# A change to a kernel

A Trainium2 kernel in raw Bass. Each change is traced through the code before it is run; then its result is given, and at the end why.

## The inputs

From the reference program:

~~~python
kernel_name = 'mk_flamingo_gated_d4_seqx_r8_7a48c4'
~~~

The reference program's inputs, by name, type and shape:

~~~text
x: float32 [8, 128, 128]
ctx_1024: float32 [8, 77, 128]
mask_Bx1xS2_ik0: int32 [8, 1, 77]
mask_Bx1xSxS2_ik1: int32 [8, 1, 128, 77]
g_xattn: float32 [4]
g_ffn: float32 [4]
L0_xattn_Wu: float32 [128, 32]
L0_xattn_Wv: float32 [128, 32]
L0_ffn_gate_w: float32 [8, 128]
L0_ffn_wg: float32 [8, 128, 176]
L0_ffn_wu: float32 [8, 128, 176]
L0_ffn_wd: float32 [8, 176, 128]
L0_ffn_swg: float32 [128, 352]
L0_ffn_swu: float32 [128, 352]
L0_ffn_swd: float32 [352, 128]
L1_xattn_Wq: float32 [128, 128]
L1_xattn_bq: float32 [128]
L1_ffn_ln_g: float32 [128]
L1_ffn_ln_b: float32 [128]
L1_ffn_router_w: float32 [128, 8]
L1_ffn_up_W: float32 [8, 128, 512]
L1_ffn_up_b: float32 [8, 512]
L1_ffn_down_W: float32 [8, 512, 128]
L1_ffn_down_b: float32 [8, 128]
L1_ffn_spec0_W: float32 [2, 512, 512]
L1_ffn_spec0_b: float32 [2, 512]
L1_ffn_ln0_g: float32 [2, 512]
L1_ffn_ln0_b: float32 [2, 512]
L1_ffn_spec1a_W: float32 [2, 512, 256]
L1_ffn_spec1a_b: float32 [2, 256]
L1_ffn_spec1b_W: float32 [2, 256, 512]
L1_ffn_spec1b_b: float32 [2, 512]
L1_ffn_ln1_g: float32 [2, 512]
L1_ffn_ln1_b: float32 [2, 512]
L1_ffn_spec2_W: float32 [2, 512, 512]
L1_ffn_spec2_b: float32 [2, 512]
L2_xattn_W: float32 [128, 256]
L2_xattn_b: float32 [128]
L2_ffn_w_gate: float32 [352, 128]
L2_ffn_w_up: float32 [352, 128]
L2_ffn_w_down: float32 [128, 352]
L3_xattn_Wq: float32 [8, 8]
L3_xattn_Wk: float32 [8, 8]
L3_xattn_Wv: float32 [8, 8]
L3_xattn_Wo: float32 [128, 128]
L3_xattn_bo: float32 [128]
L3_ffn_router_w: float32 [128, 8]
L3_ffn_router_b: float32 [8]
L3_ffn_w1: float32 [8, 128, 512]
L3_ffn_b1: float32 [8, 512]
L3_ffn_w2: float32 [8, 512, 128]
L3_ffn_b2: float32 [8, 128]
~~~

## The kernel

This version passes the check below. Parts that the changes do not touch are left out, as marked.

~~~python
import numpy as np
import concourse.bass as bass
from concourse import mybir
from contextlib import ExitStack
B, S, D = 8, 128, 128
T = B * S
KC = 77
NH, DK = 16, 8
R0 = 32
E = 8
HALF = 512
TH = HALF // S
I0 = 176
F1, F2 = 512, 256
F3 = 512
I2 = 352
QB = 16
EPS = 1e-5
MASKED = -1.0e30
# ... lines 20 to 22 left out
RING = (0, 1, 2, 3, 6, 7)
# ... lines 24 to 32 left out
    at = dict(raw=0)
    def area(unit, kind, base, cols, rows=128):
        raw = at["raw"] if at["raw"] + cols <= RAWCOLS else 0
        at["raw"] = raw + cols
        areas.append(dict(unit=unit, kind=kind, base=base, cols=cols, rows=rows, raw=raw, n=len(areas)))
# ... lines 38 to 57 left out
        unit = {0: 0, 1: E0P, 3: E0P + E}[layer] + e
        return dict(kind=kind, layer=layer, e=e, h=h, i=i, unit=unit, **more)
    def strips(unit, kinds=None):
# ... lines 61 to 71 left out
    before = {0: strips(0) + strips(1), 1: strips(E0P), 3: strips(E0P + E) + strips(E0P + E + 1)}
# ... lines 73 to 81 left out
        first = [piece("wgt", layer, e, k, 0) for k in range(2)] if e == 0 and h == 0 else []
# ... lines 83 to 138 left out
    for layer in (0, 1, 3):
# ... lines 140 to 179 left out
def program(nc, a, out):
    fp32, fp32r = mybir.dt.float32, mybir.dt.float32r
    bf16, i32, u32 = mybir.dt.bfloat16, mybir.dt.int32, mybir.dt.uint32
    ALU, ACT, AX = mybir.AluOpType, mybir.ActivationFunctionType, mybir.AxisListType
    BEFORE, ORDER, READERS, SLOT_FREE, AREAS = plan()
    NRING = len(RING)
# ... lines 186 to 189 left out
        u, kind = r["unit"], r["kind"]
# ... lines 191 to 198 left out
        layer, e = (1, u - E0P) if u < E0P + E else (3, u - E0P - E)
# ... lines 200 to 218 left out
    with ctx:
        def sb(name, shape, dt=fp32):
            return ctx.enter_context(nc.sbuf_tensor(name, shape, dt))
        def sem(name):
            return ctx.enter_context(nc.semaphore(name))
        X = sb("X", [128, B, D])
        XN = sb("XN", [128, B, D])
        XT = sb("XT", [128, T])
        XTh = sb("XTh", [128, T], fp32r)
# ... lines 228 to 230 left out
        CT = sb("CT", [128, B * KC])
        V1 = sb("V1", [KC, B, NH * (DK + 1)])
        RAW = sb("RAW", [128, RAWCOLS])
# ... lines 234 to 243 left out
        G = sb("G", [128, 4, HALF])
        turned_at = nc.sbuf_base
        SN = sb("SN", [128, 2, 4 * HALF])
        XM = nc.alloc_sbuf_tensor_at("XM", [128, B, D], fp32, offset=turned_at)
# ... lines 248 to 253 left out
        ATT = over("ATT", 0, [128, 8 * HALF])
        ATT3 = over("ATT3", 1, [128, 8 * HALF])
        ATT2 = over("ATT2", 2, [128, 8 * HALF])
        QT = ATT[:, 0:T]
# ... lines 258 to 260 left out
        ON = ATT2[:, 2048:3072]
        TMP = ATT3[:, 0:D]
# ... lines 263 to 266 left out
        CSB = ATT2[:, 0:T]
        QA = ATT[:, 0:T]
        QC = ATT[:, 1024:2048]
# ... lines 270 to 276 stand in the diff
        ones = sb("ones", [1, 128])
# ... lines 278 to 284 left out
        GW0 = sb("GW0", [128, E])
        WQ1 = sb("WQ1", [128, D])
        BQ1 = sb("BQ1", [128, 1])
# ... lines 288 to 293 left out
        ROW = over("ROW", 3, [33, 4 * F1])
        ROWr = sb("ROWr", [33, 4 * F1], fp32r)
        DB1 = sb("DB1", [128, E])
        W2A = sb("W2A", [128, 2 * D])
        B2A = sb("B2A", [1, D])
        W2R = sb("W2R", [128, 3, 3, D])
        W2S = [sb("W2S0", [128, I2]), sb("W2S1", [128, I2])]
        W2Q = over("W2Q", 3, [128, 2 * I2 + 3 * D])
# ... lines 302 to 309 left out
        MI = nc.alloc_sbuf_tensor_at("MI", [128, B * KC], i32, offset=hidden_at + hidden_bytes + 4 * 2752)
        MB1 = sb("MB1", [128, B * KC], bf16)
        MB3 = nc.alloc_sbuf_tensor_at("MB3", [128, B * KC], bf16, offset=ctx_at + 4 * 10 * B * E)
        ANY = sb("ANY", [128, B])
        CS = sb("CS", [128, B])
        ST = sb("ST", [128, B, 6])
        MV = sb("MV", [128, B, 2])
        VE = sb("VE", [128, B])
        RSTD = sb("RSTD", [128, B])
        MHALF = sb("MHALF", [128, B])
        MX = sb("MX", [128, NH])
        RC = sb("RC", [128, NH])
# ... lines 322 to 324 left out
        YW = nc.alloc_sbuf_tensor_at("YW", [128, T], fp32, offset=ctx_at)
        RM = sb("RM", [128, 4, B])
# ... lines 327 to 333 stand in the diff
        pool_const, pool_step = sem("pool_const"), sem("pool_step")
# ... lines 335 to 341 stand in the diff
        a0_pt, a0_ptc, a0_o = sem("a0_pt"), sem("a0_ptc"), sem("a0_o")
        q_full, q_ready = sem("q_full"), sem("q_ready")
        v1_ready, k3_full, k3_ready, v3_full, v3_ready = (sem("v1_ready"), sem("k3_full"), sem("k3_ready"),
# ... lines 345 to 348 left out
        ont_full, ont_ready, wo_full = sem("ont_full"), sem("ont_ready"), sem("wo_full")
        max_done = sem("max_done")
        csb_ready, a2_full = sem("csb_ready"), sem("a2_full")
# ... lines 352 to 354 left out
        y0_full, y0_copied, y_turned = sem("y0_full"), sem("y0_copied"), sem("y_turned")
        y_added, x_done = sem("y_added"), sem("x_done")
        act_high = sem("act_high")
        ring_full, act_freed, dve_freed = sem("ring_full"), sem("act_freed"), sem("dve_freed")
        split_done, down_full, down_free = sem("split_done"), sem("down_full"), sem("down_free")
        tvar_ready, trstd_ready, norm_done = sem("tvar_ready"), sem("trstd_ready"), sem("norm_done")
        wq_ready, wq_full, wq_copied, xq_ready = sem("wq_ready"), sem("wq_full"), sem("wq_copied"), sem("xq_ready")
# ... lines 362 to 368 stand in the diff
        def unit_used(eng, unit):
            if unit < E0P:
                eng.wait_ge(y0_full, 2)
# ... lines 372 to 374 left out
        def reader(j):
            name, n = READERS[j]
            return {"act": act_freed, "dve": dve_freed, "split": split_done}[name], n
# ... lines 378 to 388 stand in the diff
            (LG1[:, 0:8], a["L1_ln0_g_cols"]), (LG1[:, 8:16], a["L1_ln1_g_cols"]),
            (LB1[:, 0:8], a["L1_ln0_b_cols"]), (LB1[:, 8:16], a["L1_ln1_b_cols"]),
            (DB1[:, :], a["L1_down_b_T"]), (B2A[:, :], a["L2_b_row"]),
            (WQK[:, :], a["L3_WqkvT_heads"]), (WO3[:, :], a["L3_Wo_T"]), (BO3[:, :], a["L3_bo_row"]),
# ... lines 393 to 401 stand in the diff
                k = min(128, I2 - 128 * c)
                LAYER2.append((W2R[0:k, m, c, :], a[name][128 * c:128 * c + k, :]))
        LAYER2.append((W2R[:, 2, :, :].rearrange("p c k -> p (c k)")[:, 0:I2], a["L2_ffn_w_down"]))
        SMALL_IN = 16 * len(SMALL)
        block = ctx.enter_context(nc.Block())
        @block.sync
        def _(sp):
# ... lines 409 to 412 left out
            for r in AREAS:
                if r["after_strip"]:
                    sp.wait_ge(lo_done, r["after_strip"])
                for c, n, src in area_loads(r):
                    dst = RAW[0:r["rows"], r["raw"] + c:r["raw"] + c + n]
# ... lines 418 to 426 stand in the diff
                                 a["mask_Bx1xSxS2_ik1"].rearrange("b o q k -> q (b o) k")).then_inc(mask3_in, 16)
            for h in range(2):
                sp.wait_ge(x_done, h + 1)
# ... lines 430 to 433 left out
        def _(pool):
            steps = [0]
            def step(ins):
                steps[0] += 1
                ins.then_inc(pool_step, 1)
                pool.wait_ge(pool_step, steps[0])
# ... lines 440 to 450 left out
            g.memset(MHALF[:, :], -0.5).then_inc(pool_const, 1)
            for e in range(E):
                last = g.memset(REV[:, :, e:e + 1], float(E - e))
# ... lines 454 to 461 stand in the diff
                hi, lo = weights(r, s["c0"], s["c1"])
                g.tensor_tensor(lo, RAW[0:r["rows"], r["raw"] + s["c0"]:r["raw"] + s["c1"]], hi.bitcast(fp32),
                                ALU.subtract).then_inc(lo_done, 1)
            def mixture(layer):
                for s in ORDER[layer]:
                    if s["kind"] == "split":
                        low_part(s)
                    elif s["kind"] in ("spec0", "spec1b"):
                        i = TH * s["h"] + s["i"]
                        pool.wait_ge(tvar_ready, s["norm"])
                        g.tensor_tensor(RSTD[:, i:i + 1], VE[:, i:i + 1], MHALF[:, 0:1], ALU.pow).then_inc(trstd_ready, 1)
                    elif s["kind"] == "down" and s["i"] == 3 and s["e"] > 0:
                        d = s["down"]
                        pool.wait_ge(down_free, d)
                        y = XT[:, s["h"] * HALF:(s["h"] + 1) * HALF]
                        if s["add"] > 1:
                            pool.wait_ge(y_added, s["add"] - 1)
                        g.tensor_tensor(y, y, YW[:, (d % 2) * HALF:(d % 2 + 1) * HALF], ALU.add).then_inc(y_added, 1)
            def prepare(layer):
                for s in BEFORE[layer]:
                    low_part(s)
# ... lines 483 to 493 left out
            step(g.memset(PICK[:, :], 0.0))
            for k in range(3):
# ... lines 496 to 501 stand in the diff
                          CTX[:, :, :].rearrange("k b (h d) -> k b h d", h=NH)).then_inc(v1_ready, 1)
# ... lines 503 to 518 left out
            mixture(3)
# ... lines 520 to 540 stand in the diff
                    if kind in ("split", "quantise", "down", "down0", "spec0", "spec1b"):
# ... lines 542 to 589 left out
            def attention(first, scale):
                g0 = first * NG
                for i in range(B * NG + EVAC_LAG):
# ... lines 593 to 597 left out
                    if i < B * NG:
                        act.wait_ge(sub_done, g + 1)
# ... lines 600 to 606 stand in the diff
                copy(CT[:, i * 4 * KC:(i + 1) * 4 * KC], PS[4 + i][:, 0:4 * KC]).then_inc(ct_ready, 1)
            turned(0)
# ... lines 609 to 625 left out
            mixture(0, 0)
            for i in range(2):
# ... lines 628 to 669 stand in the diff
                copy(ONT[:, i * HALF:(i + 1) * HALF], PS[i][:, :]).then_inc(ont_ready, 1)
            turned(7, split=True)
            mixture(2, 3)
        @block.vector
        def _(dve):
            v = nc.vector
            steps = [0]
            def step(ins):
                steps[0] += 1
                ins.then_inc(dve_step, 1)
            def settle():
                dve.wait_ge(dve_step, steps[0])
            def now(ins):
                step(ins)
# ... lines 684 to 704 stand in the diff
                r = s["area"]
                if s["strip"] == r["first"]:
# ... lines 707 to 711 left out
            def prepare(layer):
                for s in BEFORE[layer]:
                    high_part(s)
# ... lines 715 to 764 left out
            def mixture(n, layer):
# ... lines 766 to 794 left out
                for s in ORDER[layer]:
# ... lines 796 to 832 left out
                    elif kind in ("spec0", "spec1b"):
                        tile_stats(s)
                        late = [s]
                        if i == TH - 1:
                            for m in ready:
                                tile_scale(m)
                            ready, late = [s], []
                    elif kind == "down" and i == 3:
                        owed.append(s)
                    for m in ready:
# ... lines 843 to 856 stand in the diff
                    return PS[g % 3][:, 0:GH * KC].rearrange("p (h k) -> p h k", h=GH)
# ... lines 858 to 888 left out
                for i in range(B * NG + WEIGH_LAG):
# ... lines 890 to 895 left out
                    if g0 <= g < g0 + B * NG and g % NG == NG - 1:
                        evacuate(g)
# ... lines 898 to 905 stand in the diff
                per = lambda i: QS[p, i, 0:nb].rearrange("p (b o) -> p b o", o=1).to_broadcast([parts, nb, QB])
# ... lines 907 to 941 stand in the diff
            dve.wait_ge(tg_ready, 1)
            now(v.tensor_scalar(ANY[:, :], ANY[:, :], tg(1), None, ALU.mult))
# ... lines 944 to 954 stand in the diff
                v.tensor_tensor(SUB[:, i * 4 * KC:(i + 1) * 4 * KC].rearrange("p (b k) -> p b k", b=4),
                                PS[4 + i][:, 0:4 * KC].rearrange("p (b k) -> p b k", b=4),
                                MX[:, 4 * i:4 * i + 4].rearrange("p (b o) -> p b o", o=1).to_broadcast([128, 4, KC]),
                                ALU.subtract).then_inc(a0_sub, 1)
            dve.wait_ge(a0_exp, 2)
# ... lines 960 to 1033 stand in the diff
            def mm(o, l, r, start=True, stop=True):
                return t_.matmul(o, l, r, start=start, stop=stop)
# ... lines 1036 to 1039 left out
            def turn(k, src, ready):
                for h in range(2):
                    for t in range(TH):
                        i = TH * h + t
                        ready(i)
                        last = t_.transpose(PS[6 + h][:, t * S:(t + 1) * S], src(i), ident[:, :])
                    last.then_inc(xnt_full, 1)
            def normed(n, buf):
                return lambda i: buf[:, i, :], lambda i: pe.wait_ge(xn_ready, n * B + i + 1)
            def logits(n, w, k):
                for t in range(B):
                    if t % TH == 0:
# ... lines 1052 to 1062 stand in the diff
                        continue
# ... lines 1064 to 1067 left out
                    def use(kind):
                        r = area_of(u, kind)
                        if i == 0:
                            pe.wait_ge(lo_done, r["ready"])
# ... lines 1072 to 1078 stand in the diff
                            mm3(ring(j + m)[:, 0:2 * I0], xt, w, True, True).then_inc(ring_full, 1)
# ... lines 1080 to 1089 left out
                    elif kind == "down0":
# ... lines 1091 to 1096 left out
                        first, last = e == 0 and i == 0, e == E0P - 1 and i == 2
                        ins = mm3(PS[4 + h][:, :], w, cols(HID[s["buf"]], i * HALF, HALF, rows), first, last)
                        if last:
# ... lines 1100 to 1106 stand in the diff
                        r = use("inner")
                        o = ring(j)
                        for f in range(4):
                            if i == 0:
                                pe.wait_ge(split_done, hidden_ready(u, h, ("up",), f))
                            at = f * width + i * 128
# ... lines 1113 to 1214 left out
            pe.wait_ge(in_ctx, 16)
            for b in range(B):
                last = t_.transpose(PS[4 + b // 4][:, (b % 4) * KC:(b % 4 + 1) * KC], CTX[:, b, :], ident[0:KC, 0:KC])
# ... lines 1218 to 1224 stand in the diff
            for i in range(2):
# ... lines 1226 to 1244 left out
            mixture(0, 0, 0)
# ... lines 1246 to 1251 stand in the diff
            pe.wait_ge(v1_ready, 1)
            pe.wait_ge(q_ready, 2)
# ... lines 1254 to 1256 left out
            mixture(1, 1, 2)
# ... lines 1258 to 1313 stand in the diff
            for b in range(B):
# ... lines 1315 to 1320 stand in the diff
                mm(PS[i][:, :], BD3[:, 0, :], XT[:, i * HALF:(i + 1) * HALF]).then_inc(q_full, 1)
            pe.wait_ge(v3_ready, 2)
# ... lines 1323 to 1343 left out
GH = 4
NG = NH // GH
# ... lines 1346 to 1386 left out
~~~

## The check

Each version is built for the chip and then run in the instruction-level simulator with its race detector on. The run must end, and the outputs must be finite and agree with the reference within bounds. A version can fail by a data race, a semaphore race, a deadlock, NaN or inf, wrong values, a read of memory that it has not written, or a refusal by the build. The simulator fills memory that was never written with NaN and refuses most reads of bytes that still belong to an earlier tile. The race detector takes semaphore waits and drains, with what follows from them, as order. Queue order serves between TensorE's matmuls and transposes, except in the row-tile case below; on another engine it does not order a compute instruction's write after an earlier compute instruction's read, whatever the distance. It also counts as data races, when nothing orders them, two engines on one PSUM bank and 32-partition quadrant, reads included; two matmuls from different row tiles of one tiling mode into one bank and quadrant; and two Pool instructions in which different Q7 cores both read or both write the same 16 partitions, the cores being counted from each operand's start partition. A wait on an engine's compute instruction covers its earlier compute instructions. Most reads of SBUF or PSUM bytes last written under another tensor's name are refused, padding included.

## Change 1, to the kernel above

~~~diff
--- before.py
+++ after.py
@@ -270,7 +270,7 @@
         QD = ATT[:, 2048:3072]
         XQ = ATT2[:, 0:T]
         HG = ATT2[:, 1024:1024 + 2 * I2]
-        HQ = ATT2[:, 2048:2048 + 2 * I2]
+        HQ = ATT[:, 3072:3072 + 2 * I2]
         HQT = ATT3[:, 0:2 * 3 * S]
         ident = sb("ident", [128, 128])
         identb = sb("identb", [128, 128], bf16)
@@ -327,7 +327,8 @@
         WG = sb("WG", [128, B * E])
         QS = sb("QS", [128, 2, 64])
         PS = [ctx.enter_context(nc.psum_tensor(f"PS{i}", [128, HALF], fp32)) for i in range(8)]
-        in_x, in_ctx, in_small = sem("in_x"), sem("in_ctx"), sem("in_small")
+        in_x, in_ctx, in_first, in_small = sem("in_x"), sem("in_ctx"), sem("in_first"), sem("in_small")
+        in_rows = sem("in_rows")
         in_w2 = sem("in_w2")
         mask1_in, mask3_in = sem("mask1_in"), sem("mask3_in")
         loaded = [sem(f"loaded{r['n']}") for r in AREAS]
@@ -335,7 +336,8 @@
         dve_step, act_step = sem("dve_step"), sem("act_step")
         const_copied = sem("const_copied")
         var_ready, rstd_ready, xn_ready = sem("var_ready"), sem("rstd_ready"), sem("xn_ready")
-        xnt_full, xt_ready, xtl_ready = sem("xnt_full"), sem("xt_ready"), sem("xtl_ready")
+        xnt_full, xt_ready = sem("xnt_full"), sem("xt_ready")
+        xth_ready, xtl_ready = sem("xth_ready"), sem("xtl_ready")
         ctxt_full, ct_ready = sem("ctxt_full"), sem("ct_ready")
         tg_ready = sem("tg_ready")
         a0_up, a0_upc, a0_s, a0_sub, a0_exp = sem("a0_up"), sem("a0_upc"), sem("a0_s"), sem("a0_sub"), sem("a0_exp")
@@ -362,7 +364,7 @@
         f2_up, f2_silu, f2_q, f2_t, f2_tc, f2_down = (sem("f2_up"), sem("f2_silu"), sem("f2_q"), sem("f2_t"),
                                                       sem("f2_tc"), sem("f2_down"))
         f2_used = sem("f2_used")
-        row_ready = sem("row_ready")
+        row_ready, rowr_zero = sem("row_ready"), sem("rowr_zero")
         stored = sem("stored")
         def copied_out(g):
             return (pt_dve, g // NG + 1) if g % NG == NG - 1 else (pt_act, (NG - 1) * (g // NG) + g % NG + 1)
@@ -378,11 +380,14 @@
         def weights(r, c0, c1, rows=None):
             rows = r["rows"] if rows is None else rows
             return WH[0:rows, r["base"] + c0:r["base"] + c1], WL[0:rows, r["base"] + c0:r["base"] + c1]
-        SMALL = [
+        FIRST = [
             (Wu[:, :], a["L0_xattn_Wu"]), (Wv[:, :], a["L0_xattn_Wv"]),
             (GB[:, 0:4], a["g_xattn"].partition_broadcast(128)),
             (GB[:, 4:8], a["g_ffn"].partition_broadcast(128)),
-            (GW0[:, :], a["L0_gate_T"]), (WQ1[:, :], a["L1_Wq_T"]), (BQ1[:, :], a["L1_bq_col"]),
+            (GW0[:, :], a["L0_gate_T"]),
+        ]
+        SMALL = [
+            (WQ1[:, :], a["L1_Wq_T"]), (BQ1[:, :], a["L1_bq_col"]),
             (LNG[:, 0:1], a["L1_ln_g_col"]), (LNG[:, 1:2], a["L1_ln_b_col"]),
             (RW1[:, :], a["L1_ffn_router_w"]), (UB1[:, :], a["L1_up_b_cols"]),
             (SB1[:, 0:4], a["L1_spec1a_b_cols"]), (SB1[:, 4:12], a["L1_spec2_b_cols"]),
@@ -393,9 +398,10 @@
             (RW3[:, :], a["L3_ffn_router_w"]), (RB3[:, :], a["L3_ffn_router_b"].partition_broadcast(128)),
             (FB3[:, :], a["L3_b1_cols"]), (DB3[:, :], a["L3_b2_T"]),
         ]
+        ROWS = []
         for p in (0, 32):
-            SMALL.append((ROW[p:p + 1, 0:2 * F1], a["L1_spec0_b_row"]))
-            SMALL.append((ROW[p:p + 1, 2 * F1:4 * F1], a["L1_spec1b_b_row"]))
+            ROWS.append((ROW[p:p + 1, 0:2 * F1], a["L1_spec0_b_row"]))
+            ROWS.append((ROW[p:p + 1, 2 * F1:4 * F1], a["L1_spec1b_b_row"]))
         LAYER2 = [(W2A[:, :], a["L2_W_T"])]
         for m, name in enumerate(("L2_ffn_w_gate", "L2_ffn_w_up")):
             for c in range(3):
@@ -418,9 +424,15 @@
                     if len(src.shape) == 3:
                         dst = dst.rearrange("p (c n) -> p c n", c=src.shape[1])
                     sp.dma_start(dst, src).then_inc(loaded[r["n"]], 16)
+                if r["unit"] == 1 and r["kind"] == "down_rest":
+                    for dst, src in SMALL:
+                        sp.dma_start(dst, src).then_inc(in_small, 16)
                 if r["unit"] == E0P and r["kind"] == "up":
                     for dst, src in LAYER2:
                         sp.dma_start(dst, src).then_inc(in_w2, 16)
+                    sp.wait_ge(y0_full, 2)
+                    for dst, src in ROWS:
+                        sp.dma_start(dst, src).then_inc(in_rows, 16)
                 if r["unit"] == E0P + E + 1 and r["kind"] == "down":
                     sp.wait_ge(down_full, LAST1["down"])
                     sp.dma_start(MI[:, :].rearrange("q (b k) -> q b k", b=B),
@@ -454,8 +466,10 @@
             last.then_inc(pool_const, 1)
             pool.wait_ge(pool_const, 6)
             def rstd(n):
-                pool.wait_ge(var_ready, n + 1)
-                g.tensor_tensor(RSTD[:, :], VE[:, :], MHALF[:, :], ALU.pow).then_inc(rstd_ready, 1)
+                for h in range(2):
+                    c = slice(TH * h, TH * h + TH)
+                    pool.wait_ge(var_ready, 2 * n + h + 1)
+                    g.tensor_tensor(RSTD[:, c], VE[:, c], MHALF[:, c], ALU.pow).then_inc(rstd_ready, 1)
             def low_part(s):
                 r = s["area"]
                 pool.wait_ge(hi_done, s["strip"])
@@ -496,6 +510,7 @@
                 step(g.affine_select(out=PICK[:, :], in_=PICK[:, :], compare_op=ALU.not_equal, fill=1.0,
                                      base=-32 * k, pattern=[[-1, E]], channel_multiplier=1))
             prepare(0)
+            g.memset(ROWr[:, :].bitcast(fp32), 0.0).then_inc(rowr_zero, 1)
             pool.wait_ge(in_ctx, 16)
             step(g.memset(V1[:, :, :], 1.0))
             g.tensor_copy(V1[:, :, :].rearrange("k b (h d) -> k b h d", h=NH)[:, :, :, 0:DK],
@@ -520,21 +535,20 @@
         @block.scalar
         def _(act):
             s = nc.scalar
-            for dst, src in SMALL:
-                act.dma_start(dst, src).then_inc(in_small, 16)
+            for dst, src in FIRST:
+                act.dma_start(dst, src).then_inc(in_first, 16)
             def copy(o, i):
                 return s.activation(o, i, ACT.Copy)
             def turned(k, split=False, affine=False):
                 for h in range(2):
                     act.wait_ge(xnt_full, 2 * k + h + 1)
                     c = slice(h * HALF, (h + 1) * HALF)
-                    dsts = [XT[:, c]] + ([XTh[:, c]] if split else [])
-                    for d in dsts:
+                    for d, ready in ((XT[:, c], xt_ready), (XTh[:, c], xth_ready))[0:1 + split]:
                         if affine:
                             last = s.activation(d, PS[6 + h][:, :], ACT.Identity, scale=LNG[:, 0:1], bias=LNG[:, 1:2])
                         else:
                             last = copy(d, PS[6 + h][:, :])
-                    last.then_inc(xt_ready, 1)
+                        last.then_inc(ready, 1)
             def mixture(n, layer):
                 for s_ in ORDER[layer]:
                     kind = s_["kind"]
@@ -600,7 +614,7 @@
                         if i >= 3:
                             act.wait_ge(pt_full, g - 2)
                         s.activation(group(PB, g), group(SUB, g), ACT.Exp, scale=scale).then_inc(exp_done, 1)
-            act.wait_ge(in_small, SMALL_IN)
+            act.wait_ge(in_first, 16 * len(FIRST))
             s.activation(TG[:, :], GB[:, :], ACT.Tanh).then_inc(tg_ready, 1)
             for i in range(2):
                 act.wait_ge(ctxt_full, i + 1)
@@ -628,42 +642,44 @@
                 act.wait_ge(y0_full, i + 1)
                 copy(XT[:, i * HALF:(i + 1) * HALF], PS[4 + i][:, :]).then_inc(y0_copied, 1)
             turned(2)
+            act.wait_ge(in_small, SMALL_IN)
             for i in range(2):
                 act.wait_ge(q_full, i + 1)
                 s.activation(QT[:, i * HALF:(i + 1) * HALF], PS[i][:, :], ACT.Identity, bias=BQ1[:, 0:1]).then_inc(q_ready, 1)
             attention(0, float(DK) ** -0.5)
             turned(3, split=True, affine=True)
             mixture(1, 1)
-            turned(4)
-            act.wait_ge(wq_full, 1)
-            copy(W2Q[:, 0:I2], PS[0][:, 0:I2])
-            copy(W2Q[:, I2:2 * I2], PS[1][:, 0:I2])
-            for c in range(3):
-                k = min(128, I2 - 128 * c)
-                last = copy(W2Q[0:k, 2 * I2 + c * D:2 * I2 + (c + 1) * D], PS[2][0:k, c * D:(c + 1) * D])
-            last.then_inc(wq_copied, 1)
-            turned(5)
-            for t in range(B):
-                act.wait_ge(f2_up, t + 1)
-                if t >= 2:
-                    act.wait_ge(f2_q, t - 1)
-                s.activation(HG[:, (t % 2) * I2:(t % 2 + 1) * I2], PS[2 * (t % 2)][:, 0:I2], ACT.Silu).then_inc(f2_silu, 1)
-                act.wait_ge(f2_t, t + 1)
-                copy(HQT[:, 3 * S * (t % 2):3 * S * (t % 2) + 2 * S], PS[4 + t % 2][:, 0:2 * S])
-                copy(HQT[0:I2 - 256, 3 * S * (t % 2) + 2 * S:3 * S * (t % 2 + 1)],
-                     PS[4 + t % 2][0:I2 - 256, 2 * S:3 * S]).then_inc(f2_tc, 1)
-            turned(6)
             for i in range(2):
                 act.wait_ge(k3_full, i + 1)
                 copy(K3T[:, i * 4 * KC:(i + 1) * 4 * KC], PS[2 + i][:, 0:4 * KC]).then_inc(k3_ready, 1)
-            for i in range(2):
-                act.wait_ge(q_full, i + 3)
-                copy(QT[:, i * HALF:(i + 1) * HALF], PS[i][:, :]).then_inc(q_ready, 1)
             for i in range(2):
                 act.wait_ge(v3_full, i + 1)
                 last = copy(V1[:, 4 * i:4 * i + 4, :].rearrange("k b (h d) -> k (b h) d", h=NH)[:, :, 0:DK],
                             PS[4 + i][0:KC, :].rearrange("k (n d) -> k n d", d=DK))
                 last.then_inc(v3_ready, 1)
+            act.wait_ge(wq_full, 1)
+            copy(W2Q[:, 0:I2], PS[2][:, 0:I2])
+            copy(W2Q[:, I2:2 * I2], PS[3][:, 0:I2])
+            for c in range(3):
+                k = min(128, I2 - 128 * c)
+                last = copy(W2Q[0:k, 2 * I2 + c * D:2 * I2 + (c + 1) * D], PS[4][0:k, c * D:(c + 1) * D])
+            last.then_inc(wq_copied, 1)
+            turned(4)
+            turned(5)
+            for p in range(B // 2):
+                for t in (2 * p, 2 * p + 1):
+                    m = t % 2
+                    act.wait_ge(f2_up, t + 1)
+                    s.activation(HG[:, m * I2:(m + 1) * I2], PS[2 * m][:, 0:I2], ACT.Silu).then_inc(f2_silu, 1)
+                for t in (2 * p, 2 * p + 1):
+                    m = 3 * S * (t % 2)
+                    act.wait_ge(f2_t, t + 1)
+                    copy(HQT[:, m:m + 2 * S], PS[4 + t % 2][:, 0:2 * S])
+                    copy(HQT[0:I2 - 256, m + 2 * S:m + 3 * S], PS[4 + t % 2][0:I2 - 256, 2 * S:3 * S]).then_inc(f2_tc, 1)
+            turned(6)
+            for i in range(2):
+                act.wait_ge(q_full, i + 3)
+                copy(QT[:, i * HALF:(i + 1) * HALF], PS[i][:, :]).then_inc(q_ready, 1)
             attention(B, float(D) ** -0.5)
             for i in range(2):
                 act.wait_ge(ont_full, i + 1)
@@ -684,21 +700,31 @@
                 settle()
             def tg(i):
                 return TG[:, i:i + 1]
-            def norm(n, src, dst):
-                for t in range(B):
+            def stats(n, h, src):
+                tiles = range(TH * h, TH * h + TH)
+                for t in tiles:
                     step(v.bn_stats(ST[:, t, :], src[:, t, :]))
                 settle()
-                for t in range(B):
+                for t in tiles:
                     step(v.bn_aggr(MV[:, t, :], ST[:, t, :]))
                 settle()
-                v.tensor_scalar(VE[:, :], MV[:, :, 1], EPS, None, ALU.add).then_inc(var_ready, 1)
-                dve.wait_ge(rstd_ready, n + 1)
-                for t in range(B):
+                c = slice(TH * h, TH * h + TH)
+                v.tensor_scalar(VE[:, c], MV[:, c, 1], EPS, None, ALU.add).then_inc(var_ready, 1)
+            def scaled(n, h, src, dst):
+                dve.wait_ge(rstd_ready, 2 * n + h + 1)
+                for t in range(TH * h, TH * h + TH):
                     v.tensor_scalar(dst[:, t, :], src[:, t, :], MV[:, t, 0:1], RSTD[:, t:t + 1],
                                     ALU.subtract, ALU.mult).then_inc(xn_ready, 1)
-            def low_of_xt(k, n):
+            def norm(n, src, dst, arrive=None):
                 for h in range(2):
-                    dve.wait_ge(xt_ready, 2 * k + h + 1)
+                    if arrive:
+                        arrive(h)
+                    stats(n, h, src)
+                for h in range(2):
+                    scaled(n, h, src, dst)
+            def low_of_xt(n):
+                for h in range(2):
+                    dve.wait_ge(xth_ready, 2 * n + h + 1)
                     c = slice(h * HALF, (h + 1) * HALF)
                     v.tensor_tensor(XTl[:, c], XT[:, c], XTh[:, c].bitcast(fp32), ALU.subtract).then_inc(xtl_ready, 1)
             def high_part(s):
@@ -843,14 +869,18 @@
                         tile_scale(m)
                 for s in owed:
                     weigh(s)
-            def summed(n, last=False):
-                for h in range(2):
+            def stream(h):
+                return X[:, TH * h:TH * h + TH, :].rearrange("p b d -> p (b d)")
+            def summed(n):
+                def arrive(h):
                     dve.wait_ge(y_turned, 2 * n + h + 1)
-                    xh = X[:, TH * h:TH * h + TH, :].rearrange("p b d -> p (b d)")
-                    v.tensor_tensor(xh, PS[6 + h][:, :], xh, ALU.add).then_inc(x_done if last else dve_step, 1)
-                    if not last:
-                        steps[0] += 1
-                settle()
+                    now(v.tensor_tensor(stream(h), PS[6 + h][:, :], stream(h), ALU.add))
+                return arrive
+            def gated(full, bank, gain):
+                def arrive(h):
+                    dve.wait_ge(full, h + 1)
+                    now(v.scalar_tensor_tensor(stream(h), PS[bank + h][:, :], gain, stream(h), ALU.mult, ALU.add))
+                return arrive
             def attention(first, layer):
                 g0 = first * NG
                 def bank(g):
@@ -898,8 +928,13 @@
                     g = g0 + i - WEIGH_LAG + 1
                     if g >= g0 and g % NG == NG - 1:
                         weighted(g // NG)
+                        if layer == 1 and g // NG - first == TH - 1:
+                            settle()
+                            stats(3, 0, X)
+                        if layer == 1 and g // NG == first:
+                            bias_rows()
                 settle()
-            def quantise(src, dst, n, parts=128, scratch=None):
+            def quantise(src, n, parts=128, scratch=None):
                 nb = n // QB
                 p = slice(0, parts)
                 blk = lambda x: x.rearrange("p (b k) -> p b k", k=QB)
@@ -907,35 +942,36 @@
                 now(v.tensor_reduce(QS[p, 0, 0:nb], blk(src), AX.X, ALU.max, apply_absolute_value=True))
                 now(v.tensor_scalar(QS[p, 0, 0:nb], QS[p, 0, 0:nb], 1.0 / 6.0, 1e-12, ALU.mult, ALU.max))
                 now(v.reciprocal(QS[p, 1, 0:nb], QS[p, 0, 0:nb]))
-                now(v.tensor_scalar(QS[p, 1, 0:nb], QS[p, 1, 0:nb], 1.0 - 2.0 ** -23, None, ALU.mult))
                 m, q = (x[p, 0:n] for x in (scratch or (QA, QC)))
-                now(v.tensor_tensor(blk(m), blk(src), per(1), ALU.mult))
-                now(v.tensor_scalar(m.bitcast(u32), m.bitcast(u32), 0x7FFFFFFF, None, ALU.bitwise_and))
-                now(v.tensor_scalar(q, m, 1.0, None, ALU.max))
-                now(v.tensor_scalar(q.bitcast(u32), q.bitcast(u32), 0x7F800000, None, ALU.bitwise_and))
-                now(v.scalar_tensor_tensor(m, q, 1.5 * 2.0 ** 22, m, ALU.mult, ALU.add))
-                now(v.scalar_tensor_tensor(q, q, -1.5 * 2.0 ** 22, m, ALU.mult, ALU.add))
-                now(v.tensor_tensor(blk(q), blk(q), per(0), ALU.mult))
-                return v.scalar_tensor_tensor(dst.bitcast(u32), src.bitcast(u32), 0x80000000, q.bitcast(u32),
-                                              ALU.bitwise_and, ALU.bitwise_or)
+                now(v.scalar_tensor_tensor(blk(m), blk(src), 1.0 - 2.0 ** -23, per(1), ALU.mult, ALU.mult))
+                now(v.tensor_scalar(q.bitcast(u32), m.bitcast(u32), 0x7F800000, None, ALU.bitwise_and))
+                now(v.tensor_scalar(q, q, 1.5 * 2.0 ** 22, 1.5 * 2.0 ** 22, ALU.mult, ALU.max))
+                now(v.tensor_tensor(m, m, q, ALU.add))
+                now(v.tensor_tensor(m, m, q, ALU.subtract))
+            def scaled_back(dst, n, parts=128, scratch=None):
+                nb = n // QB
+                p = slice(0, parts)
+                blk = lambda x: x.rearrange("p (b k) -> p b k", k=QB)
+                m = (scratch or (QA, QC))[0][p, 0:n]
+                scale = QS[p, 0, 0:nb].rearrange("p (b o) -> p b o", o=1).to_broadcast([parts, nb, QB])
+                return v.tensor_tensor(blk(dst), blk(m), scale, ALU.mult)
             def quantise_weights(i):
                 if i == 0:
                     dve.wait_ge(in_w2, 16 * len(LAYER2))
                 if i < 6:
                     k = min(128, I2 - 128 * (i % 3))
                     w = W2R[0:k, i // 3, i % 3, :]
-                    now(quantise(w, w, D, k, W2S))
+                    quantise(w, D, k, W2S)
+                    now(scaled_back(w, D, k, W2S))
                 else:
                     w = W2R[:, 2, :, :].rearrange("p c k -> p (c k)")[:, 0:I2]
-                    quantise(w, w, I2, 128, W2S).then_inc(wq_ready, 1)
+                    quantise(w, I2, 128, W2S)
+                    scaled_back(w, I2, 128, W2S).then_inc(wq_ready, 1)
                     dve.wait_ge(wq_ready, 1)
             dve.wait_ge(in_x, 16)
-            for t in range(B):
-                step(v.bn_stats(ST[:, t, :], X[:, t, :]))
+            norm(0, X, XN)
             dve.wait_ge(pool_const, 6)
             v.tensor_copy(identb[:, :], ident[:, :]).then_inc(const_copied, 1)
-            settle()
-            norm(0, X, XN)
             dve.wait_ge(mask1_in, 16)
             now(v.tensor_scalar(SUB[:, 0:B * KC], MI[:, :], 0.0, None, ALU.not_equal))
             now(v.tensor_reduce(ANY[:, :], SUB[:, 0:B * KC].rearrange("p (b k) -> p b k", b=B), AX.X, ALU.max))
@@ -944,11 +980,12 @@
             v.tensor_scalar(MB1[:, :], MI[:, :], 0.0, MASKED, ALU.is_equal, ALU.mult).then_inc(const_copied, 1)
             dve.wait_ge(const_copied, 2)
             prepare(0)
-            dve.wait_ge(in_small, SMALL_IN)
-            now(v.memset(ROWr[:, :].bitcast(fp32), 0.0))
-            now(v.tensor_copy(ROWr[0:1, :], ROW[0:1, :]))
-            now(v.tensor_copy(ROWr[32:33, :], ROW[32:33, :]))
-            v.tensor_tensor(ROWr[32:33, :], ROW[32:33, :], ROWr[32:33, :].bitcast(fp32), ALU.subtract).then_inc(row_ready, 1)
+            def bias_rows():
+                dve.wait_ge(in_rows, 16 * len(ROWS))
+                dve.wait_ge(rowr_zero, 1)
+                now(v.tensor_copy(ROWr[0:1, :], ROW[0:1, :]))
+                now(v.tensor_copy(ROWr[32:33, :], ROW[32:33, :]))
+                v.tensor_tensor(ROWr[32:33, :], ROW[32:33, :], ROWr[32:33, :].bitcast(fp32), ALU.subtract).then_inc(row_ready, 1)
             for i in range(2):
                 dve.wait_ge(a0_s, i + 1)
                 now(v.tensor_reduce(MX[:, 4 * i:4 * i + 4], PS[4 + i][:, 0:4 * KC].rearrange("p (b k) -> p b k", b=4), AX.X, ALU.max))
@@ -960,74 +997,80 @@
             now(v.tensor_reduce(RC[:, 0:B], PB[:, 0:B * KC].rearrange("p (b k) -> p b k", b=B), AX.X, ALU.add))
             now(v.reciprocal(RC[:, 8:8 + B], RC[:, 0:B]))
             now(v.tensor_scalar(RC[:, 0:B], RC[:, 8:8 + B], tg(0), None, ALU.mult))
-            for i in range(2):
-                dve.wait_ge(a0_o, i + 1)
+            def weighted_values(h):
+                dve.wait_ge(a0_o, h + 1)
                 for t in range(TH):
-                    b = TH * i + t
-                    step(v.scalar_tensor_tensor(X[:, b, :], PS[i][:, t * D:(t + 1) * D], RC[:, b:b + 1], X[:, b, :],
+                    b = TH * h + t
+                    step(v.scalar_tensor_tensor(X[:, b, :], PS[h][:, t * D:(t + 1) * D], RC[:, b:b + 1], X[:, b, :],
                                                 ALU.mult, ALU.add))
-            settle()
-            norm(1, X, XN)
-            low_of_xt(1, 0)
+                settle()
+            norm(1, X, XN, weighted_values)
+            low_of_xt(0)
             mixture(0, 0)
-            summed(0)
-            norm(2, X, XN)
+            norm(2, X, XN, summed(0))
             prepare(1)
             attention(0, 1)
-            norm(3, X, XN)
-            dve.wait_ge(xn_ready, 4 * B)
-            norm(4, XN, XM)
+            stats(3, 1, X)
+            for h in range(2):
+                scaled(3, h, X, XN)
+                dve.wait_ge(xn_ready, 3 * B + TH * (h + 1))
+                stats(4, h, XN)
+            for h in range(2):
+                scaled(4, h, XN, XM)
             now(v.scalar_tensor_tensor(X[:, :, :].rearrange("p b d -> p (b d)"), XN[:, :, :].rearrange("p b d -> p (b d)"),
                                        tg(5), X[:, :, :].rearrange("p b d -> p (b d)"), ALU.mult, ALU.add))
-            low_of_xt(3, 1)
+            low_of_xt(1)
             mixture(1, 1)
-            summed(1)
-            norm(5, X, XN)
-            prepare(3)
-            now(v.tensor_reduce(CS[:, :], CT[:, :].rearrange("p (b k) -> p b k", b=B), AX.X, ALU.add))
-            v.tensor_scalar(CSB.rearrange("p (b s) -> p b s", b=B),
-                            CS[:, :].rearrange("p (b o) -> p b o", o=1).to_broadcast([128, B, S]), 1.0 / KC, None,
-                            ALU.mult).then_inc(csb_ready, 1)
-            for h in range(2):
-                dve.wait_ge(a2_full, h + 1)
-                xh = X[:, TH * h:TH * h + TH, :].rearrange("p b d -> p (b d)")
-                now(v.scalar_tensor_tensor(xh, PS[4 + h][:, :], tg(2), xh, ALU.mult, ALU.add))
-            norm(6, X, XN)
-            dve.wait_ge(xn_ready, 7 * B)
-            quantise(XN[:, :, :].rearrange("p b d -> p (b d)"), XQ, T).then_inc(xq_ready, 1)
-            dve.wait_ge(xq_ready, 1)
-            for t in range(B):
-                dve.wait_ge(f2_silu, t + 1)
-                hg = HG[:, (t % 2) * I2:(t % 2 + 1) * I2]
-                v.tensor_tensor(QD[:, 0:I2], hg, PS[2 * (t % 2) + 1][:, 0:I2], ALU.mult).then_inc(f2_used, 1)
-                dve.wait_ge(f2_used, t + 1)
-                if t >= 2:
-                    dve.wait_ge(f2_t, t - 1)
-                quantise(QD[:, 0:I2], HQ[:, (t % 2) * I2:(t % 2 + 1) * I2], I2).then_inc(f2_q, 1)
-                dve.wait_ge(f2_q, t + 1)
-                if t >= 1:
-                    dve.wait_ge(f2_down, t)
-                    now(v.scalar_tensor_tensor(X[:, t - 1, :], PS[6 + (t - 1) % 2][:, 0:D], tg(6), X[:, t - 1, :],
-                                               ALU.mult, ALU.add))
-            dve.wait_ge(f2_down, B)
-            now(v.scalar_tensor_tensor(X[:, B - 1, :], PS[6 + (B - 1) % 2][:, 0:D], tg(6), X[:, B - 1, :], ALU.mult, ALU.add))
-            dve.wait_ge(mask3_in, 16)
-            now(v.tensor_scalar(MB3[:, :], MI[:, :], 0.0, MASKED, ALU.is_equal, ALU.mult))
             for m in range(3):
                 last = v.tensor_tensor(BD3[:, m, :].rearrange("p (h e) -> p h e", h=NH),
                                        WQK[:, m * DK:(m + 1) * DK].rearrange("p (o e) -> p o e", o=1).to_broadcast([128, NH, DK]),
                                        HM[:, :].rearrange("p (h o) -> p h o", o=1).to_broadcast([128, NH, DK]), ALU.mult)
             last.then_inc(bd3_ready, 1)
-            norm(7, X, XN)
+            now(v.tensor_reduce(CS[:, :], CT[:, :].rearrange("p (b k) -> p b k", b=B), AX.X, ALU.add))
+            v.tensor_scalar(CSB.rearrange("p (b s) -> p b s", b=B),
+                            CS[:, :].rearrange("p (b o) -> p b o", o=1).to_broadcast([128, B, S]), 1.0 / KC, None,
+                            ALU.mult).then_inc(csb_ready, 1)
+            norm(5, X, XN, summed(1))
+            prepare(3)
+            dve.wait_ge(mask3_in, 16)
+            now(v.tensor_scalar(MB3[:, :], MI[:, :], 0.0, MASKED, ALU.is_equal, ALU.mult))
+            norm(6, X, XN, gated(a2_full, 0, tg(2)))
+            for h in range(2):
+                dve.wait_ge(xn_ready, 6 * B + TH * (h + 1))
+                quantise(XN[:, TH * h:TH * h + TH, :].rearrange("p b d -> p (b d)"), HALF)
+                scaled_back(XQ[:, h * HALF:(h + 1) * HALF], HALF).then_inc(xq_ready, 1)
+                dve.wait_ge(xq_ready, h + 1)
+            def down_added(p):
+                dve.wait_ge(f2_down, 2 * p + 2)
+                for t in (2 * p, 2 * p + 1):
+                    step(v.scalar_tensor_tensor(X[:, t, :], PS[6 + t % 2][:, 0:D], tg(6), X[:, t, :], ALU.mult, ALU.add))
+                settle()
+            for p in range(B // 2):
+                for t in (2 * p, 2 * p + 1):
+                    dve.wait_ge(f2_silu, t + 1)
+                    m = t % 2
+                    v.tensor_tensor(QD[:, m * I2:(m + 1) * I2], HG[:, m * I2:(m + 1) * I2], PS[2 * m + 1][:, 0:I2],
+                                    ALU.mult).then_inc(f2_used, 1)
+                dve.wait_ge(f2_used, 2 * p + 2)
+                quantise(QD[:, 0:2 * I2], 2 * I2)
+                if p >= 1:
+                    down_added(p - 1)
+                    dve.wait_ge(f2_t, 2 * p)
+                if p == B // 4 + 1:
+                    stats(7, 0, X)
+                scaled_back(HQ, 2 * I2).then_inc(f2_q, 1)
+                dve.wait_ge(f2_q, p + 1)
+            down_added(B // 2 - 1)
+            stats(7, 1, X)
+            for h in range(2):
+                scaled(7, h, X, XN)
             attention(B, 3)
+            norm(8, X, XN, gated(wo_full, 2, tg(3)))
+            low_of_xt(2)
+            mixture(2, 3)
             for h in range(2):
-                dve.wait_ge(wo_full, h + 1)
-                xh = X[:, TH * h:TH * h + TH, :].rearrange("p b d -> p (b d)")
-                now(v.scalar_tensor_tensor(xh, PS[2 + h][:, :], tg(3), xh, ALU.mult, ALU.add))
-            norm(8, X, XN)
-            low_of_xt(7, 2)
-            mixture(2, 3)
-            summed(2, last=True)
+                dve.wait_ge(y_turned, 4 + h + 1)
+                v.tensor_tensor(stream(h), PS[6 + h][:, :], stream(h), ALU.add).then_inc(x_done, 1)
         @block.tensor
         def _(pe):
             t_ = nc.tensor
@@ -1052,11 +1095,15 @@
                         pe.wait_ge(xt_ready, 2 * k + t // TH + 1)
                     last = mm(PS[4][:, t * E:(t + 1) * E], XT[:, t * S:(t + 1) * S], w)
                 last.then_inc(logit_full, 1)
-            def ring(j):
-                if j >= NRING:
-                    pe.wait_ge(*reader(j - NRING))
-                return PS[RING[j % NRING]]
             def mixture(n, layer, first_xtl):
+                start = ORDER[layer][0]["job"]
+                def ring(j):
+                    if j >= NRING:
+                        pe.wait_ge(*reader(j - NRING))
+                    b = RING[j % NRING]
+                    if j < start + NRING and b >= 6:
+                        pe.wait_ge(xth_ready, first_xtl + b - 5)
+                    return PS[b]
                 for s in ORDER[layer]:
                     kind = s["kind"]
                     if kind in ("split", "quantise", "route"):
@@ -1072,7 +1119,7 @@
                         return r
                     if kind == "gate_up":
                         if i == 0:
-                            pe.wait_ge(xtl_ready, first_xtl + 2)
+                            pe.wait_ge(xtl_ready, first_xtl + h + 1)
                         xt = cols(x, i * S, S)
                         for m, name in enumerate(("gate", "up")):
                             w = weights(use(name), 0, 2 * I0)
@@ -1100,7 +1147,7 @@
                             ins.then_inc(y0_full, 1)
                     elif kind == "up":
                         w = weights(use("up"), i * 128, (i + 1) * 128)
-                        pe.wait_ge(xtl_ready, first_xtl + 2)
+                        pe.wait_ge(xtl_ready, first_xtl + h + 1)
                         mm3(ring(j)[:, :], w, x, True, True).then_inc(ring_full, 1)
                     elif kind in ("spec1a", "spec2"):
                         width = F2 if kind == "spec1a" else F1
@@ -1218,7 +1265,7 @@
                 if b % 4 == 3:
                     last.then_inc(ctxt_full, 1)
             turn(0, *normed(0, XN))
-            pe.wait_ge(in_small, SMALL_IN)
+            pe.wait_ge(in_first, 16 * len(FIRST))
             for i in range(2):
                 pe.wait_ge(xt_ready, i + 1)
                 mm(PS[i][0:R0, :], Wu[:, :], XT[:, i * HALF:(i + 1) * HALF]).then_inc(a0_up, 1)
@@ -1246,6 +1293,7 @@
             pe.wait_ge(split_done, LAST0["hid"])
             turn_back(0)
             turn(2, *normed(2, XN))
+            pe.wait_ge(in_small, SMALL_IN)
             for i in range(2):
                 pe.wait_ge(xt_ready, 4 + i + 1)
                 mm(PS[i][:, :], WQ1[:, :], XT[:, i * HALF:(i + 1) * HALF]).then_inc(q_full, 1)
@@ -1258,56 +1306,6 @@
             pe.wait_ge(y_added, LAST1["add"])
             pe.wait_ge(act_freed, LAST1["act"])
             turn_back(1)
-            turn(4, *normed(5, XN))
-            pe.wait_ge(csb_ready, 1)
-            pe.wait_ge(in_w2, 16 * len(LAYER2))
-            for t in range(B):
-                if t % TH == 0:
-                    pe.wait_ge(xt_ready, 8 + t // TH + 1)
-                o = PS[4 + t // TH][:, (t % TH) * D:(t % TH + 1) * D]
-                mm(o, XT[:, t * S:(t + 1) * S], W2A[:, 0:D], True, False)
-                mm(o, CSB[:, t * S:(t + 1) * S], W2A[:, D:2 * D], False, False)
-                last = mm(o, ones[:, :], B2A[:, :], False, True)
-                if t % TH == TH - 1:
-                    last.then_inc(a2_full, 1)
-            pe.wait_ge(wq_ready, 1)
-            for m in range(2):
-                for c in range(3):
-                    k = min(128, I2 - 128 * c)
-                    t_.transpose(PS[m][:, c * 128:c * 128 + k], W2R[0:k, m, c, :], ident[0:k, 0:k])
-            wd = W2R[:, 2, :, :].rearrange("p c k -> p (c k)")
-            for c in range(3):
-                k = min(128, I2 - 128 * c)
-                last = t_.transpose(PS[2][0:k, c * D:(c + 1) * D], wd[:, c * 128:c * 128 + k], ident[:, :])
-            last.then_inc(wq_full, 1)
-            turn(5, lambda i: XQ[:, i * D:(i + 1) * D], lambda i: pe.wait_ge(xq_ready, 1))
-            pe.wait_ge(wq_copied, 1)
-            def down2(t):
-                pe.wait_ge(f2_tc, t + 1)
-                for c in range(3):
-                    k = min(128, I2 - 128 * c)
-                    at = 3 * S * (t % 2) + c * S
-                    last = mm(PS[6 + t % 2][:, 0:D], HQT[0:k, at:at + S], W2Q[0:k, 2 * I2 + c * D:2 * I2 + (c + 1) * D], c == 0, c == 2)
-                last.then_inc(f2_down, 1)
-            def up2(t):
-                if t % TH == 0:
-                    pe.wait_ge(xt_ready, 10 + t // TH + 1)
-                if t >= 2:
-                    pe.wait_ge(f2_used, t - 1)
-                mm(PS[2 * (t % 2)][:, 0:I2], XT[:, t * S:(t + 1) * S], W2Q[:, 0:I2])
-                mm(PS[2 * (t % 2) + 1][:, 0:I2], XT[:, t * S:(t + 1) * S], W2Q[:, I2:2 * I2]).then_inc(f2_up, 1)
-            up2(0)
-            pe.wait_ge(xt_ready, 12)
-            for t in range(B):
-                if t + 1 < B:
-                    up2(t + 1)
-                pe.wait_ge(f2_q, t + 1)
-                for c in range(3):
-                    k = min(128, I2 - 128 * c)
-                    last = t_.transpose(PS[4 + t % 2][0:k, c * S:(c + 1) * S],
-                                        HQ[:, (t % 2) * I2 + c * 128:(t % 2) * I2 + c * 128 + k], ident[:, :])
-                last.then_inc(f2_t, 1)
-                down2(t)
             pe.wait_ge(bd3_ready, 1)
             for i in range(2):
                 mm(PS[2 + i][:, 0:4 * KC], BD3[:, 1, :], CT[:, i * 4 * KC:(i + 1) * 4 * KC]).then_inc(k3_full, 1)
@@ -1315,6 +1313,60 @@
                 last = mm(PS[4 + b // 4][0:KC, (b % 4) * D:(b % 4 + 1) * D], CT[:, b * KC:(b + 1) * KC], BD3[:, 2, :])
                 if b % 4 == 3:
                     last.then_inc(v3_full, 1)
+            pe.wait_ge(csb_ready, 1)
+            pe.wait_ge(in_w2, 16 * len(LAYER2))
+            out2 = lambda t: PS[t // TH][:, (t % TH) * D:(t % TH + 1) * D]
+            for t in range(B):
+                mm(out2(t), CSB[:, t * S:(t + 1) * S], W2A[:, D:2 * D], t % TH == 0, False)
+                mm(out2(t), ones[:, :], B2A[:, :], False, False)
+            pe.wait_ge(wq_ready, 1)
+            pe.wait_ge(k3_ready, 2)
+            pe.wait_ge(v3_ready, 2)
+            for m in range(2):
+                for c in range(3):
+                    k = min(128, I2 - 128 * c)
+                    t_.transpose(PS[2 + m][:, c * 128:c * 128 + k], W2R[0:k, m, c, :], ident[0:k, 0:k])
+            wd = W2R[:, 2, :, :].rearrange("p c k -> p (c k)")
+            for c in range(3):
+                k = min(128, I2 - 128 * c)
+                last = t_.transpose(PS[4][0:k, c * D:(c + 1) * D], wd[:, c * 128:c * 128 + k], ident[:, :])
+            last.then_inc(wq_full, 1)
+            turn(4, *normed(5, XN))
+            for t in range(B):
+                if t % TH == 0:
+                    pe.wait_ge(xt_ready, 8 + t // TH + 1)
+                last = mm(out2(t), XT[:, t * S:(t + 1) * S], W2A[:, 0:D], False, t % TH == TH - 1)
+                if t % TH == TH - 1:
+                    last.then_inc(a2_full, 1)
+            turn(5, lambda i: XQ[:, i * D:(i + 1) * D], lambda i: pe.wait_ge(xq_ready, i // TH + 1))
+            pe.wait_ge(wq_copied, 1)
+            def up2(p):
+                if p % 2 == 0:
+                    pe.wait_ge(xt_ready, 10 + p // 2 + 1)
+                for t in (2 * p, 2 * p + 1):
+                    m = 2 * (t % 2)
+                    if p >= 1:
+                        pe.wait_ge(f2_used, t - 1)
+                    mm(PS[m][:, 0:I2], XT[:, t * S:(t + 1) * S], W2Q[:, 0:I2])
+                    mm(PS[m + 1][:, 0:I2], XT[:, t * S:(t + 1) * S], W2Q[:, I2:2 * I2]).then_inc(f2_up, 1)
+            up2(0)
+            for p in range(B // 2):
+                if p + 1 < B // 2:
+                    up2(p + 1)
+                pe.wait_ge(f2_q, p + 1)
+                for t in (2 * p, 2 * p + 1):
+                    for c in range(3):
+                        k = min(128, I2 - 128 * c)
+                        last = t_.transpose(PS[4 + t % 2][0:k, c * S:(c + 1) * S],
+                                            HQ[:, (t % 2) * I2 + c * 128:(t % 2) * I2 + c * 128 + k], ident[:, :])
+                    last.then_inc(f2_t, 1)
+                for t in (2 * p, 2 * p + 1):
+                    pe.wait_ge(f2_tc, t + 1)
+                    for c in range(3):
+                        k = min(128, I2 - 128 * c)
+                        at = 3 * S * (t % 2) + c * S
+                        last = mm(PS[6 + t % 2][:, 0:D], HQT[0:k, at:at + S], W2Q[0:k, 2 * I2 + c * D:2 * I2 + (c + 1) * D], c == 0, c == 2)
+                    last.then_inc(f2_down, 1)
             turn(6, *normed(7, XN))
             for i in range(2):
                 pe.wait_ge(xt_ready, 12 + i + 1)
~~~

### Trace

1. The hunks in order.
 - HQ moves from ATT2[2048:2752] to ATT[3072:3776].
 - New semaphores: in_first, in_rows, xth_ready, rowr_zero.
 - SMALL is split into FIRST (ACT queue), SMALL and ROWS (both SP).
 - Pool's rstd works in halves, and Pool zeroes ROWr.
 - ACT: turned signals XT and XTh separately. The K3T and V1 copies come before layer 2, the W2Q copies read PS2, PS3 and PS4, and the layer-2 FFN runs in pairs.
 - DVE: norm becomes stats plus scaled. bias_rows sits in attention, quantise is rewritten, BD3, CSB and MB3 move up, and the FFN runs in pairs.
 - PE: ring waits on xth_ready for PS6/PS7, xtl_ready is waited per half, the a2 groups use PS0/PS1, and the FFN runs in pairs.

2. Input loads. Does any reader lose its wait? ACT reads GB after `act.wait_ge(in_first, 16 * len(FIRST))`, that is 80. PE reads Wu after the same value, and GW0 comes later. PE reads WQ1 after in_small, and ACT reads BQ1 after in_small. DVE has lost its own in_small wait. It reads WQK for BD3 only after attention 0, whose scores need q_ready from ACT, which ACT signals after in_small. That order is transitive. SMALL is issued only if an area has unit 1 and kind `down_rest`; the list of areas is left out.

3. ROW lies over hidden slot 3. Its DMA follows `sp.wait_ge(y0_full, 2)`, which ends PE's layer-0 hidden reads. DVE waits in_rows 64 (four loads) and rowr_zero before reading. The later hidden writes of layer 1 depend on xn_ready of norm 3, issued after bias_rows on DVE. Can SP's stall starve layer 0? It holds back only areas after unit E0P "up", while BEFORE[1] holds strips(E0P), prepared after mixture 0. No cycle is visible. Whether PB or SUB share ROW's columns is in left-out lines.

4. Norm counts. For n=0, DVE raises var_ready to 1 and 2; Pool answers with rstd_ready 1 and 2, and `scaled` waits for 1 and 2. For n=3, stats(3,0) gives 7 and stats(3,1) gives 8; scaled(3,0) waits for 7. Then xn_ready 3B+4=28 is waited before stats(4,0) rewrites MV[0:4], and var_ready becomes 9. scaled(3,1) waits for 8, then 32, and stats(4,1) gives 10. Pool's RSTD rewrite for n=4 follows the reads, because var_ready 9 comes after the wait on 28. For n=7, stats(7,0) runs at p=3, when tiles 0..3 were added at p=1 and p=2, and stats(7,1) runs after down_added(3). The sequences agree.

5. In norm(1), arrive(0) writes X[0:4] and settles, stats follows, then the second half. `scaled` starts after both, so PE's turn, gated on xn_ready, follows every DVE read of PS0/PS1. The same argument covers PS6/PS7 in summed(1) before turn(4).

6. XT and XTh. `for d, ready in (...)[0:1 + split]` gives one or two pairs. Each turned adds 2 to xt_ready, as before. xth_ready rises only in turned 1, 3 and 7, to 2, 4 and 6. low_of_xt(0), (1) and (2) wait for 1..2, 3..4 and 5..6. XT is copied before XTh on ACT, so the XTh wait covers XT. In ring, bank 6 waits first_xtl+1 and bank 7 waits first_xtl+2, so PE cannot write PS6/PS7 while ACT still copies from them. `ORDER[layer][0]["job"]` needs a job key on the first entry; that construction is left out. The half wait on xtl_ready matches the half index h of the job.

7. End of layer 1. PE waits for y_added and act_freed before turn_back(1), then writes PS2, PS3, PS4, PS5, and PS0, PS1. Could DVE still read a ring bank? The last y_added follows DVE's owed weigh, and a wait on an engine's compute instruction covers its earlier compute instructions. CSB now goes into slot 2 before y_turned. DVE has passed the final weigh, which reads the last down result, and PE completes matmuls in order, so the hidden reads are over. The wait inside weigh is left out. BD3's storage is not printed either.

8. The a2 groups. At t=0 the CSB matmul has start=True on PS0, clearing the bank's bits; ones adds with False. At t=1 start=False meets clear bits and overwrites, then adds. t=4 starts PS1. The XT matmuls come later with False, and the bits are set, so they add. The Trainium skill's PSUM page, on the four PSUM rules, gives exactly this idiom for disjoint columns. Between them PE writes only PS2, PS3, PS4, PS6 and PS7, so no `first_mm` or transpose clears those bits.

9. W2Q. The transposes into PS2, PS3, PS4 wait for k3_ready 2 and v3_ready 2, so ACT's reads are done. ACT's order is k3, v3, wq, turned(4), and PE's is the same. up2(0) comes after wq_copied. No cycle appears. XQ overwrites CSB only after a2_full 2, which covers the CSB matmuls.

10. Quantise arithmetic. q keeps the exponent of m: for |m| in [1,2) q is 1.5·2^22, spacing 0.5; in [2,4) spacing 1; in [4,8) spacing 2. Below 1 the max holds 0.5. These are the 4-bit float steps. For negative m the sum q+m stays in the same binade, and q is an even number of spacings, so ties are symmetric. The 1-2^-23 factor now multiplies src first, a last-bit difference. scaled_back restores the scale with the sign kept. Sizes: nb=32 for HALF and 44 for 704, inside QS's 64. 352/16=22, so no block straddles tiles. Each step of `quantise` itself is inside `now`.

11. The FFN pairs, p=0. up2(0) fills PS0..PS3 after xt_ready 11, ACT writes HG twice, and DVE raises f2_used to 2. PE's up2(1) waits for 1 (t=2) and 2 (t=3), so HG, PS0 and PS2 (read by silu) and PS1 and PS3 are free. p=1: DVE multiplies, quantises, waits f2_down 2, adds, waits f2_t 2, writes HQ, and f2_q becomes 2. PE's downs into PS6/PS7 for p=1 follow f2_q 2, hence follow DVE's adds. Its transposes into PS4/PS5 follow f2_tc 2. ACT rewrites HQT after f2_t 3, behind the earlier downs on PE. up2(2) waits xt_ready 12. p=3: f2_down 6, f2_t 6, f2_q 4, then f2_down 8. All values are reached, with no cycle.

12. Could HQ at ATT[3072:3776] meet QA (0:704), QC (1024:1728) or QD (2048:2752)? It does not. K3T and V1 must now survive this phase. V1 is its own tensor, while K3T's place is left out, and it might share columns with HQ, HG or QD. No printed line shows an overlap.

13. MB3 overlaps YW's bytes (offset 2560 in a 4096-byte row). Its write moves before norm 6 but after summed(1), whose y_turned follows y_added, so Pool's YW reads are over. mask3_in needs SP past the layer-3 areas, and prepare(3) on DVE still precedes the wait. That closes as well.

14. Weighing. No printed line gives a failure. The riskiest new access is the early PE write into PS0..PS5 after turn_back(1), closed by `pe.wait_ge(y_added, LAST1["add"])` together with act_freed. Residual doubt lies in hidden lines: K3T's place, the `down_rest` area and the job key. The forecast is a pass.

Verdict before the run: it passes the check (chance of passing: 73 in 100).

### Result

The version passed the check.

## Why change 1 passed

A near version failed with a data race:

~~~text
PsumBankConflict: PSUM bank conflict (core 0): PE WRITE(PS7) and the earlier Activation READ(PS7) both use PSUM bank 7, partitions 0-31, and nothing orders them: the earlier instruction is Activation instruction #22 and engine PE is only synchronized with Activation instructions through #21.
Prior Instruction I-665 : ACT Activation out=[dt.float32r@XTh_set+512:[[1024, 128], [1, 512]]] in=[dt.float32@PS7_set:[[512, 128], [1, 512]], 0, 1, 0] func=ActivationFunctionType.Copy  update:S[xth_ready]++1
[cut]
~~~

From that version to this one:

~~~diff
--- before.py
+++ after.py
@@ -1096,9 +1096,13 @@
                     last = mm(PS[4][:, t * E:(t + 1) * E], XT[:, t * S:(t + 1) * S], w)
                 last.then_inc(logit_full, 1)
-            def ring(j):
-                if j >= NRING:
-                    pe.wait_ge(*reader(j - NRING))
-                return PS[RING[j % NRING]]
             def mixture(n, layer, first_xtl):
+                start = ORDER[layer][0]["job"]
+                def ring(j):
+                    if j >= NRING:
+                        pe.wait_ge(*reader(j - NRING))
+                    b = RING[j % NRING]
+                    if j < start + NRING and b >= 6:
+                        pe.wait_ge(xth_ready, first_xtl + b - 5)
+                    return PS[b]
                 for s in ORDER[layer]:
                     kind = s["kind"]
@@ -1314,5 +1318,5 @@
             out2 = lambda t: PS[t // TH][:, (t % TH) * D:(t % TH + 1) * D]
             for t in range(B):
-                mm(out2(t), CSB[:, t * S:(t + 1) * S], W2A[:, D:2 * D], True, False)
+                mm(out2(t), CSB[:, t * S:(t + 1) * S], W2A[:, D:2 * D], t % TH == 0, False)
                 mm(out2(t), ones[:, :], B2A[:, :], False, False)
             pe.wait_ge(wq_ready, 1)
@@ -1332,5 +1336,5 @@
                 if t % TH == 0:
                     pe.wait_ge(xt_ready, 8 + t // TH + 1)
-                last = mm(out2(t), XT[:, t * S:(t + 1) * S], W2A[:, 0:D], False, True)
+                last = mm(out2(t), XT[:, t * S:(t + 1) * S], W2A[:, 0:D], False, t % TH == TH - 1)
                 if t % TH == TH - 1:
                     last.then_inc(a2_full, 1)
~~~

The weakest place is the first ring write to banks 6 and 7 in each mixture. `turn` leaves the normed activations in PS6 and PS7, and ACT copies each bank twice, to XT and then to XTh. Before the change, `last.then_inc(xt_ready, 1)` fired after the XTh copy, and `gate_up` waited `first_xtl + 2`, so both banks were drained.

Now xt_ready rises after the XT copy alone, and half 0 waits only `first_xtl + h + 1`. The near version returned the bank with no wait on `xth_ready`. Its message names ACT I-665, the XTh+512 copy out of PS7, which signals `xth_ready`. PE was synchronized only through ACT #21, one instruction short of #22; #21 is likely the XT copy of the same bank. The PE instruction is cut from the message; it is likely the first matmul sent to ring bank 7.

In this version `pe.wait_ge(xth_ready, first_xtl + b - 5)` asks for first_xtl+1 at bank 6 and first_xtl+2 at bank 7, on each bank's first ring use (`j < start + NRING`). With first_xtl 0 these are 1 and 2. Later uses wait on `reader(j - NRING)`.

The deciding rule is one bank and quadrant, two engines, nothing ordering them. It comes from the message, and the PSUM page agrees.

On a chip. No chip run of this version is shown, and a pass in the simulator leaves that open.

The trace in hindsight. The forecast was right. Step 6 decided it: it derived both bank waits and said PE cannot write while ACT still copies. It did not spell out that the per-half xtl wait leaves bank 7 open for half 0. Step 14 ranked the writes to PS0..PS5 as riskiest, while the near version's fault was at PS7.

Step 13 is false in "mask3_in needs SP past the layer-3 areas": the mask load is issued at unit `E0P + E + 1`, kind `down`, the second layer-3 expert, after `down_full`.

Steps 2, 3, 6, 7 and 12 leaned on left-out lines: the `down_rest` area, PB and SUB, the job key and `turned(1)`, weigh's wait, K3T's place. The pass settles these for the simulator only.

To carry over. When one semaphore covering two reads of a PSUM bank is split into two, or a wait for both halves becomes a wait per half, check for every later writer of that bank that it still waits for the last read.
